# A change to a kernel

A Trainium2 kernel in raw Bass. Each change is traced through the code before it is run; then its result is given, and at the end why.

## The inputs

From the reference program:

~~~python
kernel_name = 'mk_flamingo_gated_d1_seqx_r4_30bc59'
~~~

The reference program's inputs, by name, type and shape:

~~~text
x: float32 [32, 112, 512]
ctx_2048: float32 [32, 375, 512]
mask_BxS2_bk0: bool [32, 375]
g_xattn: float32 [1]
g_ffn: float32 [1]
L0_ffn_Wg: float32 [512, 8]
L0_ffn_W: float32 [8, 512, 512]
L0_ffn_b: float32 [8, 512]
~~~

## The kernel

This version passes the check below. Parts that the changes do not touch are left out, as marked.

~~~python
from contextlib import ExitStack
import concourse.bass as bass
from concourse import mybir
F32 = mybir.dt.float32
F32R = mybir.dt.float32r
BF16 = mybir.dt.bfloat16
I32 = mybir.dt.int32
U32 = mybir.dt.uint32
U8 = mybir.dt.uint8
ALU = mybir.AluOpType
ACT = mybir.ActivationFunctionType
AX = mybir.AxisListType
P = 128
EPS = 1e-5
MASKED = -float(2**104)
TURN = 4
class Stage:
    def __init__(self, eng, name, shift):
        self.eng, self.reg = eng, eng.alloc_register(name)
        eng.reg_mov(self.reg, TURN + shift + 1)
    def number(self, j):
        return j.at + 1 if j.turn is None else self.eng.snap(self.reg)
    def begin(self, j):
        if j.turn is not None:
            self.eng.reg_add(self.reg, self.reg, 1)
class Count:
    def __init__(self, at, turn=None):
        self.at, self.turn = at, turn
    def plus(self, n):
        return Count(self.at + n, self.turn)
    def times(self, factor, more=0):
        if self.turn is None:
            return factor * self.at + more
        return self.turn * (factor * TURN) + (factor * self.at + more)
    def rounds(self, slots):
        if self.turn is None:
            return self.at // slots
        return self.turn * (TURN // slots) + self.at // slots
    def slot(self, slots):
        return self.at % slots
    def at_least(self, n):
        least = self.at if self.turn is None else TURN + self.at
        assert self.turn is None or least >= n
        return least >= n
    def within(self, n):
        return self.turn is not None or 0 <= self.at < n
def loop_end(last):
    return (last - 4) // TURN * TURN
def run(eng, first, last, body, loop_from=TURN):
    loop_to = loop_end(last)
    for n in range(first, loop_from):
        body(Count(n))
    with eng.Fori(loop_from // TURN, loop_to // TURN) as turn:
        for at in range(TURN):
            body(Count(at, turn))
    for n in range(loop_to, last):
        body(Count(n))
def build(nc, x, ctx, mask, g_attn, g_ffn, w_gate, w_exp, b_exp, out):
    B, S, D = x.shape
    M = ctx.shape[1]
    E = w_gate.shape[1]
    N = B * S
    KC = D // P
    MC = 3
    MP = M // MC
    SCALE = 1.0 / float(D) ** 0.5
    REGION = 4096
    TILES = (N + E * (P - 1)) // P
    TAIL = loop_end(B + 2)
    SNAP = TAIL - 2
    EARLY = -(-(SNAP * S - E * (P - 1)) // P) // TURN * TURN
    NO_TOKEN = N
    LIST = E * REGION + P
    FILL = 64
    assert M == MC * MP and MP <= P and REGION >= N + P and B % TURN == 0 and S < P
    assert TAIL + TURN == B and 2 * TURN < EARLY < TILES
    x_rows = x.rearrange("b s d -> (b s) d")
    mid = nc.dram_tensor("mid_rows", (N + 1, D), F32, kind="Internal").ap()
    mask_rows = nc.dram_tensor("mask_rows", (B, M), BF16, kind="Internal").ap()
    lst = nc.dram_tensor("token_list", (LIST, 4), F32, kind="Internal").ap()
    with ExitStack() as stack:
        def sb(name, shape, dt=F32):
            return stack.enter_context(nc.sbuf_tensor(name, shape, dt))
        def ps(name):
            return stack.enter_context(nc.psum_tensor(name, [P, 512], F32))
        def sem(name):
            return stack.enter_context(nc.semaphore(name))
        ident = sb("ident", [P, P])
        ones = sb("ones", [P, P])
        ones_bf = sb("ones_bf", [P, P], BF16)
        before = sb("before", [P, P], BF16)
# ... lines 92 to 102 left out
        w_raw = sb("w_raw", [P, 2, D])
        w_hi = sb("w_hi", [P, E * KC * D], F32R)
        w_lo = sb("w_lo", [P, E * KC * D], F32R)
        wg_sb = sb("wg_sb", [P, KC, E])
        b_part = [sb(f"b_part{i}", [E * KC, P], BF16) for i in range(3)]
        b_rows = sb("b_rows", [3 * E, D], BF16)
        mask_u8 = sb("mask_u8", [B, M], U8)
# ... lines 110 to 116 left out
        x_sb = sb("x_sb", [S, 4, D])
        ctx_sb = sb("ctx_sb", [P, 4, MC, D])
        xn = sb("xn", [S, D])
        xnT = sb("xnT", [P, KC, S])
        ctxT = sb("ctxT", [P, KC, M])
        pr = sb("pr", [S, M])
        prT = sb("prT", [MP, MC, S])
        x2 = sb("x2", [S, D])
        xn2 = sb("xn2", [S, D])
        b_raw, b_rest = xn2[0:E * KC, 0:P], [xn2[0:E * KC, (i + 1) * P:(i + 2) * P] for i in range(2)]
        xn2T = sb("xn2T", [P, KC, S])
        st1 = sb("st1", [S, 2, 6])
        mv1 = sb("mv1", [S, 2, 2])
# ... lines 130 to 179 left out
        read_ps = ps("read_ps")
        prob_ps = ps("prob_ps")
        xT_ps = ps("xT_ps")
        small_ps = ps("small_ps")
        lg_ps = small_ps[0:S, P:P + E]
        rank_ps = small_ps[0:S, P + E:P + 2 * E]
        valid_ps = small_ps[:, 256:256 + B]
        count_ps = prob_ps[0:1, MC * S:MC * S + E]
        row_ps = ctx_ps
        y_ps = score_ps
# ... lines 190 to 204 left out
        set_dve, any_ok, valid_mm, th_ok, gv_ok = (sem(n) for n in ("set_dve", "any_ok", "valid_mm", "th_ok", "gv_ok"))
        st1_ok, mv1_ok, ve1_ok, rs1_ok, nm1_ok, xn_ok = (
            sem(n) for n in ("st1_ok", "mv1_ok", "ve1_ok", "rs1_ok", "nm1_ok", "xn_ok"))
        xnT_mm, xnT_ok = sem("xnT_mm"), sem("xnT_ok")
        ctxT_mm = sem("ctxT_mm")
        ctxT_act, ctxT_dve = sem("ctxT_act"), sem("ctxT_dve")
        score_mm, max_ok, nbias_ok, pr_ok = sem("score_mm"), sem("max_ok"), sem("nbias_ok"), sem("pr_ok")
        prT_mm, prT_ok, read_mm = sem("prT_mm"), sem("prT_ok"), sem("read_mm")
        rinv_ok, rscale_ok, x2_ok = sem("rinv_ok"), sem("rscale_ok"), sem("x2_ok")
        st2_ok, mv2_ok, ve2_ok, rs2_ok, nm2_ok, xn2_ok, id_ok = (
            sem(n) for n in ("st2_ok", "mv2_ok", "ve2_ok", "rs2_ok", "nm2_ok", "xn2_ok", "id_ok"))
        xn2T_mm, xn2T_ok, lg_mm = sem("xn2T_mm"), sem("xn2T_ok"), sem("lg_mm")
        lmax_ok, lsh_ok, lsum_ok, key_ok, kmax_ok, hot_ok = (
            sem(n) for n in ("lmax_ok", "lsh_ok", "lsum_ok", "key_ok", "kmax_ok", "hot_ok"))
        linv_ok, scale_ok, rank_mm, acc_ok, posm_ok, posf_ok, pos_ok = (
            sem(n) for n in ("linv_ok", "scale_ok", "rank_mm", "acc_ok", "posm_ok", "posf_ok", "pos_ok"))
        count_mm, map_step, map_ok = sem("count_mm"), sem("map_step"), sem("map_ok")
        rnT_hi_ok = sem("rnT_hi_ok")
        take_ok, put_ok, rn_ok, rnT_mm, rnT_ok, y_mm, y_ok = (
            sem(n) for n in ("take_ok", "put_ok", "rn_ok", "rnT_mm", "rnT_ok", "y_mm", "y_ok"))
        CONSTS = 16
        block = stack.enter_context(nc.Block())
        @block.sync
        def _(sp):
            def load(j):
                sp.dma_start(x_sb[:, j.slot(4), :], x_rows[bass.ds(j.times(S), S), :]).then_inc(x_ld[j.slot(4)], 16)
                sp.dma_start(ctx_sb[0:MP, j.slot(4), :, :],
                             ctx[bass.ds(j.times(1), 1), :, :].rearrange("o (c p) d -> p (o c) d", c=MC)
                             ).then_inc(ctx_ld[j.slot(4)], 16)
            def load_mask(j):
                sp.dma_start(mask_row[:, j.slot(4), :], mask_rows[bass.ds(j.times(1), 1), :]
                             ).then_inc(mask_in[j.slot(4)], 16)
            def load_w(w):
                sp.dma_start(w_raw[:, w.slot(2), :], w_exp[bass.ds(w.times(P), P), :]).then_inc(w_ld[w.slot(2)], 16)
# ... lines 239 to 246 left out
            for j in range(4):
                load_mask(Count(j))
            sp.dma_start(wg_sb[:, :, :], w_gate.rearrange("(k p) e -> p k e", p=P)).then_inc(wg_ld, 16)
            sp.dma_start(b_raw, b_exp.rearrange("e (c f) -> (e c) f", f=P)).then_inc(b_ld, 16)
            load(Count(2))
# ... lines 252 to 260 left out
            sp.dma_start(mid[N:N + 1, :].rearrange("o (k p) -> o k p", p=P),
                         zeros[:, :].rearrange("o (k p) -> o k p", k=1).to_broadcast([1, KC, P])).then_inc(zero_st, 16)
            for i in range(3):
                sp.wait_ge(b_ok, (1, 3, 5)[i])
                sp.dma_start(b_rows[i * E:(i + 1) * E, :].rearrange("e (k p) -> e k p", p=P), b_part[i][:, :]
                             ).then_inc(b_mv, 16)
            def batch(i):
                if i.plus(2).within(B):
                    sp.wait_ge(w_lo_ok, i.times(1, 1))
                    load_w(i.plus(2))
                sp.wait_ge(x2_ok, i.times(1, 1))
                sp.dma_start(mid[bass.ds(i.times(S), S), :], x2[:, :]).then_inc(mid_st[i.slot(2)], 16)
                if i.plus(4).within(B):
                    load(i.plus(4))
                    load_mask(i.plus(4))
            run(sp, 0, B - 2, batch)
            def load_list(t):
                base = sp.value_load(tile_base[0:1, bass.ds(t.times(1), 1)], min_val=0, max_val=LIST - P)
                if t.at_least(4):
                    sp.wait_ge(take_ok, t.times(1, -3))
                sp.dma_start(li[:, bass.ds(t.times(1), 1), :].rearrange("p o c -> p (o c)"), lst[bass.ds(base, P), :]
                             ).then_inc(list_ld[t.slot(4)], 16)
# ... lines 283 to 300 left out
        def _(pool):
            pool.memset(ident[:, :], 0.0).then_inc(const, 1)
            pool.memset(ones_bf[:, :], 1.0).then_inc(const, 1)
            pool.memset(ones[:, :], 1.0).then_inc(const, 1)
# ... lines 305 to 307 left out
            pool.wait_ge(const, 6)
            pool.affine_select(out=ident[:, :], in_=ident[:, :], compare_op=ALU.not_equal, fill=1.0, base=0,
                               pattern=[[-1, P]], channel_multiplier=1).then_inc(const, 1)
            filing = Stage(pool, "filing", -2)
            gathering = Stage(pool, "gathering", 4)
            scattering = Stage(pool, "scattering", 0)
            def split(w):
                pool.tensor_tensor(w_lo[:, bass.ds(w.times(D), D)], w_raw[:, w.slot(2), :],
                                   w_hi[:, bass.ds(w.times(D), D)].bitcast(F32), ALU.subtract).then_inc(w_lo_ok, 1)
            def spread(j, mv, ve, rstd, shift, mv_ok, ve_ok, rs_ok, nm_ok, w=None):
                pool.wait_ge(mv_ok, j.times(1, 1))
                pool.tensor_tensor(ve[:, 0:1], mv[:, 1:2], eps[0:S, :], ALU.add).then_inc(ve_ok, 1)
                pool.tensor_tensor(ve[:, 1:2], mv[:, 0:1], minus[0:S, :], ALU.mult).then_inc(ve_ok, 1)
                pool.wait_ge(ve_ok, j.times(2, 2))
                pool.tensor_tensor(rstd, ve[:, 0:1], half[0:S, :], ALU.pow).then_inc(rs_ok, 1)
                if w is not None:
                    pool.wait_ge(w_ld[w.slot(2)], w.rounds(2) * 16 + 16)
                    pool.wait_ge(w_hi_ok, w.times(1, 1))
                pool.wait_ge(rs_ok, j.times(1, 1))
                pool.tensor_tensor(shift, ve[:, 1:2], rstd, ALU.mult).then_inc(nm_ok, 1)
            def stats1(j):
                a = j.slot(2)
                if j.at_least(2):
                    pool.wait_ge(xn_ok, j.times(1, -1))
                spread(j, mv1[:, a, :], ve1[:, a, :], ln1[:, a, 0:1], ln1[:, a, 1:2], mv1_ok, ve1_ok, rs1_ok, nm1_ok)
            def name(j):
                b = j.slot(4)
                if j.at_least(4):
                    pool.wait_ge(list_st[b], j.rounds(4) * 16)
                pool.tensor_copy(pay[:, b, 0:1], token_ids[0:S, bass.ds(j.times(1), 1)]).then_inc(id_ok, 1)
            def stats2(j):
                a, b = j.slot(2), j.slot(4)
                w = j.plus(1)
                spread(j, mv2[:, a, :], ve2[:, a, :], pay[:, b, 2:3], pay[:, b, 3:4], mv2_ok, ve2_ok, rs2_ok, nm2_ok,
                       w if w.within(B) else None)
                if w.within(B):
                    split(w)
            def file(j):
                now = filing.number(j)
                pool.wait_ge(pos_ok, now)
                pool.wait_ge(scale_ok, now)
                filing.begin(j)
                pool.indirect_dma_start(lst, bass.IndirectOffsetOnAxis(pos[:, j.slot(4):j.slot(4) + 1], 0),
                                        pay[:, j.slot(4), :], None).then_inc(list_st[j.slot(4)], 16)
# ... lines 352 to 379 left out
            def batch(i):
# ... lines 381 to 386 left out
                if i.plus(2).within(B):
                    stats1(i.plus(2))
                if i.turn is None and i.at == B + 1:
                    tile(Count(1))
                if i.plus(-2).within(B):
                    if i.plus(-2).at == 0 and i.turn is None:
                        pool.wait_ge(fill_st, 32)
                    file(i.plus(-2))
                if i.within(B):
                    name(i)
            def gather(t):
# ... lines 398 to 401 left out
                elif t.at == 0:
                    for s in range(2):
                        pool.wait_ge(mid_st[s], 16 * (SNAP // 2))
                if not t.at_least(4):
                    pool.wait_ge(read_mm, B - 3 + t.at)
                pool.wait_ge(take_ok, now)
                gathering.begin(t)
                source = mid[0:SNAP * S, :] if t.turn is None and t.at < 2 * TURN else mid
                pool.indirect_dma_start(rows[:, b, :], None, source,
                                        bass.IndirectOffsetOnAxis(take[:, b:b + 1], 0)).then_inc(row_ld[b], 16)
            def scatter(t):
                b = t.slot(4)
                now = scattering.number(t)
                pool.wait_ge(put_ok, now)
                pool.wait_ge(y_ok, now)
                scattering.begin(t)
                pool.indirect_dma_start(out, bass.IndirectOffsetOnAxis(put[:, b:b + 1], 0), res[:, b, :], None,
                                        bounds_check=N - 1, oob_is_err=False).then_inc(out_st[b], 16)
            def tile(i):
                if i.plus(4).within(TILES):
                    gather(i.plus(4))
                if i.within(TILES):
                    scatter(i)
            def batch_and_tiles(i):
                batch(i)
                at = i.at if i.turn is None else 0
                if at == B - 2:
                    tile(Count(-4))
                if at == B - 1:
                    tile(Count(-3))
                    tile(Count(-2))
                if at == B:
                    tile(Count(-1))
                    tile(Count(0))
            run(pool, -2, B + 2, batch_and_tiles)
            pool.wait_ge(zero_st, 16)
            for s in range(2):
                pool.wait_ge(mid_st[s], 16 * (B // 2))
            run(pool, 2, TILES, tile)
        @block.scalar
        def _(act):
            act.wait_ge(gate_ld, 32)
            act.activation(gate_th[:, :], gate_in[:, :], ACT.Tanh).then_inc(th_ok, 1)
            def ctx_part(j, k):
                act.wait_ge(ctxT_mm, j.times(4, k + 1))
                if k == 0 and j.at_least(1):
                    act.wait_ge(score_mm, j.times(1))
                act.activation(ctxT[:, k, :], ctx_ps[k % 2][:, 0:M], ACT.Copy).then_inc(ctxT_act, 1)
            def tile(t):
                act.wait_ge(rnT_mm, t.times(1, 1))
                if t.at_least(2):
                    act.wait_ge(y_mm, t.times(1, -1))
                act.activation(rnT_hi[:, t.slot(2), :], row_ps[t.slot(2)][:, :], ACT.Copy).then_inc(rnT_hi_ok, 1)
            def batch(i):
                j = i.plus(-2)
                w = i
                if i.turn is None and i.at >= B:
                    tile(Count(0 if i.at == B else 2))
                if w.within(B):
                    act.wait_ge(w_ld[w.slot(2)], w.rounds(2) * 16 + 16)
                if j.within(B):
                    act.wait_ge(lsh_ok, j.times(1, 1))
                    act.activation(lexp[:, :], lsh[:, j.slot(2), :], ACT.Exp,
                                   accum_out=lsum[:, j.slot(2):j.slot(2) + 1]).then_inc(lsum_ok, 1)
                if w.within(B):
                    act.activation(w_hi[:, bass.ds(w.times(D), D)], w_raw[:, w.slot(2), :], ACT.Copy).then_inc(w_hi_ok, 1)
                j = i.plus(2)
                if j.within(B):
                    ctx_part(j, 0)
                if i.turn is None and i.at == B:
                    tile(Count(1))
                j = i.plus(-1)
                if j.within(B):
                    act.wait_ge(xn2T_mm, j.times(1, 1))
                    if j.at_least(1):
                        act.wait_ge(lg_mm, j.times(1))
                    act.activation(xn2T[:, :, :].rearrange("p k s -> p (k s)"), xT_ps[:, 0:KC * S], ACT.Copy
                                   ).then_inc(xn2T_ok, 1)
                j = i.plus(2)
                if j.within(B):
                    ctx_part(j, 2)
                    ctx_part(j, 3)
                j = i.plus(1)
                if j.within(B):
                    a = j.slot(2)
                    act.wait_ge(nbias_ok, j.times(1, 1))
                    if j.at_least(1):
                        act.wait_ge(prT_mm, j.times(1))
                    if j.at_least(2):
                        act.wait_ge(rinv_ok, j.times(1, -1))
                    act.activation(pr[:, :], score_ps[a][0:S, 0:M], ACT.Exp, bias=nbias[:, a:a + 1], scale=SCALE,
                                   accum_out=psum_row[:, a:a + 1]).then_inc(pr_ok, 1)
                j = i.plus(2)
                if j.within(B):
                    act.wait_ge(xnT_mm, j.times(1, 1))
                    if j.at_least(1):
                        act.wait_ge(score_mm, j.times(1))
                    act.activation(xnT[:, :, :].rearrange("p k s -> p (k s)"), xT_ps[:, 0:KC * S],
                                   ACT.Copy).then_inc(xnT_ok, 1)
            run(act, -2, B + 2, batch)
            run(act, 3, TILES, tile)
        @block.vector
        def _(dve):
            dve.wait_ge(mask_ld, 16)
            dve.tensor_scalar(mask_add[:, :], mask_u8[:, :], -1.0, -MASKED, ALU.add, ALU.mult).then_inc(mask_ok, 1)
            dve.tensor_reduce(any_valid[:, :], mask_u8[:, :], AX.X, ALU.max).then_inc(mask_ok, 1)
            aggregating1 = Stage(dve, "aggregating1", 2)
            aggregating2 = Stage(dve, "aggregating2", -1)
            def stats1(j):
                a = j.slot(2)
                dve.wait_ge(x_ld[j.slot(4)], j.rounds(4) * 16 + 16)
                dve.bn_stats(st1[:, a, :], x_sb[:, j.slot(4), :]).then_inc(st1_ok, 1)
            def aggregate1(j):
                a = j.slot(2)
                now = aggregating1.number(j)
                if j.at_least(2):
                    dve.wait_ge(nm1_ok, j.times(1, -1))
                dve.wait_ge(st1_ok, now)
                aggregating1.begin(j)
                dve.bn_aggr(mv1[:, a, :], st1[:, a, :]).then_inc(mv1_ok, 1)
            def apply1(j):
                a = j.slot(2)
                dve.wait_ge(nm1_ok, j.times(1, 1))
                if j.at_least(1):
                    dve.wait_ge(xnT_mm, j.times(1))
                dve.tensor_scalar(xn[:, :], x_sb[:, j.slot(4), :], ln1[:, a, 0:1], ln1[:, a, 1:2],
                                  ALU.mult, ALU.add).then_inc(xn_ok, 1)
            def apply2(j):
                a, b = j.slot(2), j.slot(4)
                dve.wait_ge(nm2_ok, j.times(1, 1))
                if j.at_least(1):
                    dve.wait_ge(xn2T_mm, j.times(1))
                dve.tensor_scalar(xn2[:, :], x2[:, :], pay[:, b, 2:3], pay[:, b, 3:4],
                                  ALU.mult, ALU.add).then_inc(xn2_ok, 1)
            def set_up():
                dve.wait_ge(mask_ok, 2)
                dve.wait_ge(const, 11)
                dve.tensor_scalar(any_diag[:, :], ident[0:B, 0:B], any_valid[:, :], None, ALU.mult).then_inc(any_ok, 1)
                dve.wait_ge(b_ld, 16)
                dve.tensor_copy(b_part[0][:, :], b_raw).then_inc(b_ok, 1)
# ... lines 542 to 554 left out
            def residual(j):
                a = j.slot(2)
                if j.at_least(1):
                    before = j.plus(-1)
                    dve.wait_ge(mid_st[before.slot(2)], before.rounds(2) * 16 + 16)
                dve.wait_ge(rscale_ok, j.times(1, 1))
                dve.wait_ge(read_mm, j.times(1, 1))
                dve.scalar_tensor_tensor(x2[:, :], read_ps[0:S, :], rscale[:, a:a + 1], x_sb[:, j.slot(4), :],
                                         ALU.mult, ALU.add).then_inc(x2_ok, 1)
            def stats2(j):
                dve.wait_ge(x2_ok, j.times(1, 1))
                dve.bn_stats(st2[:, j.slot(2), :], x2[:, :]).then_inc(st2_ok, 1)
            def aggregate2(j):
                now = aggregating2.number(j)
                if j.at_least(2):
                    dve.wait_ge(nm2_ok, j.times(1, -1))
                dve.wait_ge(st2_ok, now)
                aggregating2.begin(j)
                dve.bn_aggr(mv2[:, j.slot(2), :], st2[:, j.slot(2), :]).then_inc(mv2_ok, 1)
            def choose(j, part):
                a = j.slot(2)
                if part == 0:
                    dve.wait_ge(lg_mm, j.times(1, 1))
                    dve.tensor_reduce(lmax[:, :], lg_ps, AX.X, ALU.max).then_inc(lmax_ok, 1)
                elif part == 1:
                    dve.wait_ge(lmax_ok, j.times(1, 1))
                    if j.at_least(2):
                        dve.wait_ge(lsum_ok, j.times(1, -1))
                    dve.tensor_scalar(lsh[:, a, :], lg_ps, lmax[:, :], None, ALU.subtract).then_inc(lsh_ok, 1)
                elif part == 2:
                    dve.wait_ge(lsh_ok, j.times(1, 1))
                    dve.scalar_tensor_tensor(key[:, :], lsh[:, a, :], 0.0, rev[0:S, :], ALU.is_ge, ALU.mult
                                             ).then_inc(key_ok, 1)
                elif part == 3:
                    dve.wait_ge(key_ok, j.times(1, 1))
                    dve.tensor_reduce(kmax[:, :], key[:, :], AX.X, ALU.max).then_inc(kmax_ok, 1)
                else:
                    dve.wait_ge(kmax_ok, j.times(1, 1))
                    dve.tensor_scalar(hot[:, a, :], key[:, :], kmax[:, :], None, ALU.is_equal).then_inc(hot_ok, 1)
            def place(j):
                a, b = j.slot(2), j.slot(4)
                dve.wait_ge(rank_mm, j.times(1, 1))
                dve.tensor_tensor(posm[:, :], rank_ps, hot[:, a, :], ALU.mult).then_inc(posm_ok, 1)
                dve.tensor_tensor(acc[0:S, :], acc[0:S, :], hot[:, a, :], ALU.add).then_inc(acc_ok, 1)
                dve.wait_ge(lsum_ok, j.times(1, 1))
                dve.reciprocal(linv[:, :], lsum[:, a:a + 1]).then_inc(linv_ok, 1)
                dve.wait_ge(posm_ok, j.times(1, 1))
                dve.tensor_reduce(pos_f[:, :], posm[:, :], AX.X, ALU.add).then_inc(posf_ok, 1)
                dve.wait_ge(id_ok, j.times(1, 1))
# ... lines 604 to 606 left out
                dve.wait_ge(posf_ok, j.times(1, 1))
                dve.tensor_copy(pos[:, b:b + 1], pos_f[:, :]).then_inc(pos_ok, 1)
            def take_rows(t):
                dve.wait_ge(list_ld[t.slot(4)], t.rounds(4) * 16 + 16)
                if t.at_least(4):
                    dve.wait_ge(row_ld[t.slot(4)], t.rounds(4) * 16)
                dve.tensor_copy(take[:, t.slot(4):t.slot(4) + 1],
                                li[:, bass.ds(t.times(1), 1), 0:1].rearrange("p o c -> p (o c)")).then_inc(take_ok, 1)
            def tile(i):
                t = i.plus(4)
                if t.within(TILES):
                    take_rows(t)
                t = i.plus(1)
                if t.within(TILES):
                    dve.wait_ge(rnT_mm, t.times(1, 1))
                    if t.at_least(2):
                        dve.wait_ge(y_mm, t.times(1, -1))
                    dve.wait_ge(rnT_hi_ok, t.times(1, 1))
                    dve.tensor_tensor(rnT_lo[:, t.slot(2), :], row_ps[t.slot(2)][:, :],
                                      rnT_hi[:, t.slot(2), :].bitcast(F32), ALU.subtract).then_inc(rnT_ok, 1)
                t = i.plus(2)
                if t.within(TILES):
                    dve.wait_ge(row_ld[t.slot(4)], t.rounds(4) * 16 + 16)
                    if t.at_least(2):
                        dve.wait_ge(rnT_mm, t.times(1, -1))
                    dve.tensor_scalar(rn[:, t.slot(2), :], rows[:, t.slot(4), :],
                                      li[:, bass.ds(t.times(1), 1), 2:3].rearrange("p o c -> p (o c)"),
                                      li[:, bass.ds(t.times(1), 1), 3:4].rearrange("p o c -> p (o c)"),
                                      ALU.mult, ALU.add).then_inc(rn_ok, 1)
                t = i
                if t.within(TILES):
                    b = t.slot(4)
                    if t.at_least(4):
                        dve.wait_ge(out_st[b], t.rounds(4) * 16)
                    dve.tensor_copy(put[:, b:b + 1], li[:, bass.ds(t.times(1), 1), 0:1].rearrange("p o c -> p (o c)")
                                    ).then_inc(put_ok, 1)
                    dve.wait_ge(y_mm, t.times(1, 1))
                    dve.scalar_tensor_tensor(res[:, b, :], y_ps[t.slot(2)][:, :],
                                             li[:, bass.ds(t.times(1), 1), 1:2].rearrange("p o c -> p (o c)"),
                                             rows[:, b, :], ALU.mult, ALU.add).then_inc(y_ok, 1)
            steps = [0]
            def step(ins):
                steps[0] += 1
                ins.then_inc(map_step, 1)
                dve.wait_ge(map_step, steps[0])
            def make_map(late, part):
                tiles = TILES - EARLY if late else EARLY
                first = EARLY if late else 0
                if part == 1:
                    dve.wait_ge(count_mm, late + 1)
                    step(dve.tensor_scalar(cnt_i[:, :], count_ps, float(P - 1) if late else 0.0, None, ALU.add))
                    step(dve.tensor_scalar(til_i[:, :], cnt_i[:, :], 7, None, ALU.arith_shift_right))
                    step(dve.tensor_copy(til[:, :], til_i[:, :]))
                    step(dve.tensor_tensor(jump[:, :], done[:, 1:E + 1], til[:, :], ALU.subtract))
                    step(dve.tensor_tensor(left[:, :], til[:, :], done[:, 0:E], ALU.subtract))
                elif part == 2:
                    step(dve.tensor_scalar(jump[:, :], jump[:, :], float(P), float(REGION), ALU.mult, ALU.add))
                    step(dve.tensor_tensor(cum3[:, :, :], upto[:, :, :], left[:, :].rearrange("o (f e) -> o f e", f=1).to_broadcast([1, E, E]), ALU.mult))
                    step(dve.tensor_reduce(cum[:, :], cum3[:, :, :], AX.X, ALU.add))
                    step(dve.tensor_tensor(past[:, 0:tiles, :], tile_no[:, 0:tiles, :],
                                           cum[:, :].rearrange("o (f e) -> o f e", f=1).to_broadcast([1, tiles, E]), ALU.is_ge))
                    step(dve.tensor_reduce(t_exp[:, 0:tiles], past[:, 0:tiles, :], AX.X, ALU.add))
                else:
                    step(dve.tensor_tensor(past_jump[:, 0:tiles, :], past[:, 0:tiles, :],
                                           jump[:, :].rearrange("o (f e) -> o f e", f=1).to_broadcast([1, tiles, E]), ALU.mult))
                    step(dve.tensor_reduce(t_jump[:, 0:tiles], past_jump[:, 0:tiles, :], AX.X, ALU.add))
                    step(dve.tensor_scalar(first_row[:, :], done[:, 0:1], float(P), None, ALU.mult))
                    step(dve.scalar_tensor_tensor(t_base[:, 0:tiles], tile_row[:, 0:tiles], first_row[:, :],
                                                  t_jump[:, 0:tiles], ALU.add, ALU.add))
                    dve.tensor_scalar(tile_base[:, first:first + tiles], t_base[:, 0:tiles], float(E * REGION), None,
                                      ALU.min).then_inc(map_ok, 1)
                    dve.tensor_scalar(tile_expert[:, first:first + tiles], t_exp[:, 0:tiles], float(E - 1), None,
                                      ALU.min).then_inc(map_ok, 1)
                    if not late:
                        step(dve.tensor_scalar(cum_cut[:, 1:E + 1], cum[:, :], float(EARLY), None, ALU.min))
                        step(dve.tensor_tensor(done[:, 0:E], cum_cut[:, 1:E + 1], cum_cut[:, 0:E], ALU.subtract))
            def batch_and_tiles(i):
                at = i.at if i.turn is None else 0
                batch(i)
                if at == TAIL:
                    make_map(0, 1)
                    make_map(0, 2)
                if at == TAIL + 1:
                    make_map(0, 3)
                if at == B - 2:
                    tile(Count(-4))
                if at == B - 1:
                    dve.wait_ge(w_lo_ok, B)
                    tile(Count(-3))
                    tile(Count(-2))
                if at == B:
                    tile(Count(0))
            def batch(i):
                read, gated, soon = i.plus(-1), i.plus(-2), i.plus(2)
                if read.within(B):
                    residual(read)
                if i.turn is None and i.at == B:
                    tile(Count(-1))
                if gated.within(B):
                    choose(gated, 0)
                if read.within(B):
                    stats2(read)
                if gated.within(B):
                    choose(gated, 1)
                if read.within(B):
                    aggregate2(read)
                if gated.within(B):
                    choose(gated, 2)
                    choose(gated, 3)
                if soon.within(B):
                    stats1(soon)
                if gated.within(B):
                    choose(gated, 4)
                if soon.within(B):
                    aggregate1(soon)
                j = i
                if j.within(B):
                    dve.wait_ge(prT_mm, j.times(1, 1))
                    if j.at_least(1):
                        dve.wait_ge(read_mm, j.times(1))
                    dve.tensor_copy(prT[:, :, :].rearrange("p c s -> p (c s)"), prob_ps[0:MP, 0:MC * S]
                                    ).then_inc(prT_ok, 1)
                if read.within(B):
                    apply2(read)
                j = i.plus(2)
                if j.within(B):
                    dve.wait_ge(ctxT_mm, j.times(4, 2))
                    if j.at_least(1):
                        dve.wait_ge(score_mm, j.times(1))
                    dve.tensor_copy(ctxT[:, 1, :], ctx_ps[1][:, 0:M]).then_inc(ctxT_dve, 1)
                if i.turn is None and i.at == B + 1:
                    tile(Count(1))
                if gated.within(B):
                    place(gated)
                if soon.within(B):
                    apply1(soon)
                j = i.plus(1)
                if j.within(B):
                    a = j.slot(2)
                    dve.wait_ge(score_mm, j.times(1, 1))
                    dve.tensor_reduce(nmax[:, a:a + 1], score_ps[a][0:S, 0:M], AX.X, ALU.max, negate=True
                                      ).then_inc(max_ok, 1)
                    dve.wait_ge(max_ok, j.times(1, 1))
                    if j.at_least(2):
                        dve.wait_ge(pr_ok, j.times(1, -1))
                    dve.tensor_scalar(nbias[:, a:a + 1], nmax[:, a:a + 1], SCALE, None, ALU.mult).then_inc(nbias_ok, 1)
                if i.turn is None and i.at == -1:
                    set_up()
                j = i
                if j.within(B):
                    a = j.slot(2)
                    dve.wait_ge(pr_ok, j.times(1, 1))
                    dve.reciprocal(rinv[:, a:a + 1], psum_row[:, a:a + 1]).then_inc(rinv_ok, 1)
                    dve.wait_ge(rinv_ok, j.times(1, 1))
                    dve.tensor_tensor(rscale[:, a:a + 1], rinv[:, a:a + 1], gv[0:S, bass.ds(j.times(1), 1)], ALU.mult
                                      ).then_inc(rscale_ok, 1)
            run(dve, -2, B + 2, batch_and_tiles)
            for n in range(2, 2 * TURN):
                tile(Count(n))
                if n < 5:
                    make_map(1, n - 1)
            run(dve, 2 * TURN, TILES, tile, loop_from=2 * TURN)
        @block.tensor
        def _(pe):
            def ctx_turn(j, k):
                if k == 0:
                    pe.wait_ge(ctx_ld[j.slot(4)], j.rounds(4) * 16 + 16)
                if k == 0 and j.at_least(1):
                    pe.wait_ge(ctxT_act, j.times(3, -1))
                if k == 1 and j.at_least(1):
                    pe.wait_ge(ctxT_act, j.times(3))
                if k == 2:
                    pe.wait_ge(ctxT_act, j.times(3, 1))
                if k == 3:
                    pe.wait_ge(ctxT_dve, j.times(1, 1))
                for c in range(MC):
                    last = pe.transpose(ctx_ps[k % 2][:, c * MP:(c + 1) * MP],
                                        ctx_sb[0:MP, j.slot(4), c, k * P:(k + 1) * P], ident[0:MP, 0:MP])
                last.then_inc(ctxT_mm, 1)
            def x_turn(j):
                pe.wait_ge(xn_ok, j.times(1, 1))
                if j.turn is not None or j.at - 2 >= 1:
                    pe.wait_ge(xn2T_ok, j.times(1, -2))
                for k in range(KC):
                    last = pe.transpose(xT_ps[:, k * S:(k + 1) * S], xn[:, k * P:(k + 1) * P],
                                        ident[0:S, 0:S])
                last.then_inc(xnT_mm, 1)
            def x2_turn(j):
                pe.wait_ge(xn2_ok, j.times(1, 1))
                pe.wait_ge(xnT_ok, j.times(1, 3) if j.turn is not None else min(j.at + 3, B))
                for k in range(KC):
                    last = pe.transpose(xT_ps[:, k * S:(k + 1) * S], xn2[:, k * P:(k + 1) * P],
                                        ident[0:S, 0:S])
                last.then_inc(xn2T_mm, 1)
            def scores(j):
                a = j.slot(2)
                pe.wait_ge(xnT_ok, j.times(1, 1))
                pe.wait_ge(ctxT_act, j.times(3, 3))
                pe.wait_ge(ctxT_dve, j.times(1, 1))
                if j.at_least(2):
                    pe.wait_ge(pr_ok, j.times(1, -1))
                for k in range(KC):
                    pe.matmul(score_ps[a][0:S, 0:M], xnT[:, k, :], ctxT[:, k, :], start=(k == 0), stop=False)
                pe.wait_ge(mask_in[j.slot(4)], j.rounds(4) * 16 + 16)
                pe.matmul(score_ps[a][0:S, 0:M], ones_bf[0:1, 0:S], mask_row[0:1, j.slot(4), :],
                          start=False, stop=True).then_inc(score_mm, 1)
            def ranks(j):
                a = j.slot(2)
                pe.wait_ge(hot_ok, j.times(1, 1))
                pe.wait_ge(acc_ok, j.times(1, 1))
                pe.matmul(rank_ps, ones_bf[:, 0:S], acc[:, :], start=True, stop=False)
                pe.matmul(rank_ps, before[0:S, 0:S], hot[:, a, :], start=False, stop=True).then_inc(rank_mm, 1)
            def read_out(j, c):
                a = j.slot(2)
                if c == 0:
                    pe.wait_ge(prT_ok, j.times(1, 1))
                    if j.at_least(1):
                        pe.wait_ge(x2_ok, j.times(1))
                last = pe.matmul(read_ps[0:S, :], prT[:, c, :], ctx_sb[0:MP, j.slot(4), c, :],
                                 start=(c == 0), stop=(c == MC - 1))
                if c == MC - 1:
                    last.then_inc(read_mm, 1)
            def tile(i):
                if i.turn is None and i.at == 0:
                    pe.wait_ge(map_ok, 2)
                if i.within(TILES):
                    expert = pe.value_load(tile_expert[0:1, bass.ds(i.times(1), 1)], min_val=0, max_val=E - 1)
                t = i.plus(1)
                if t.within(TILES):
                    a = t.slot(2)
                    pe.wait_ge(rn_ok, t.times(1, 1))
                    if t.at_least(2):
                        pe.wait_ge(rnT_ok, t.times(1, -1))
                    for k in range(KC):
                        last = pe.transpose(row_ps[a][:, k * P:(k + 1) * P], rn[:, a, k * P:(k + 1) * P], ident[:, :])
                    last.then_inc(rnT_mm, 1)
                t = i
                if t.within(TILES):
                    a = t.slot(2)
                    pe.wait_ge(rnT_ok, t.times(1, 1))
                    if t.at_least(2):
                        pe.wait_ge(y_ok, t.times(1, -1))
                    for k in range(KC):
                        chunk = bass.ds(expert * (KC * D) + k * D, D)
                        hi, lo = rnT_hi[:, a, k * P:(k + 1) * P], rnT_lo[:, a, k * P:(k + 1) * P]
                        pe.matmul(y_ps[a][:, :], hi, w_hi[:, chunk], start=(k == 0), stop=False)
                        pe.matmul(y_ps[a][:, :], lo, w_hi[:, chunk], start=False, stop=False)
                        pe.matmul(y_ps[a][:, :], hi, w_lo[:, chunk], start=False, stop=False)
                    pe.matmul(y_ps[a][:, :], b_pick[:, bass.ds(expert, 1), :].rearrange("q o p -> q (o p)"), b_rows[:, :],
                              start=False, stop=True).then_inc(y_mm, 1)
            def count():
                pe.matmul(count_ps, ones_bf[0:S, 0:1], acc[0:S, :], start=True, stop=True).then_inc(count_mm, 1)
            def batch(i):
                if i.turn is None and i.at == B:
                    pe.wait_ge(w_lo_ok, B)
                    pe.wait_ge(pick_ok, 4)
                    pe.wait_ge(b_mv, 48)
                    tile(Count(0))
                if i.turn is None and i.at == B + 1:
                    tile(Count(1))
                scored, now, turned, gated = i.plus(1), i, i.plus(2), i.plus(-1)
                if scored.within(B):
                    scores(scored)
                if now.within(B):
                    pe.wait_ge(pr_ok, now.times(1, 1))
                    if now.at_least(1):
                        pe.wait_ge(prT_ok, now.times(1))
                    if i.turn is None and i.at == TAIL:
                        pe.wait_ge(acc_ok, SNAP + 1)
                        count()
                    if i.turn is None and i.at == TAIL + 1:
                        pe.wait_ge(map_step, 1)
                    for c in range(MC):
                        last = pe.transpose(prob_ps[0:MP, c * S:(c + 1) * S], pr[:, c * MP:(c + 1) * MP],
                                            ident[0:S, 0:S])
                    last.then_inc(prT_mm, 1)
                if turned.within(B):
                    ctx_turn(turned, 0)
                    ctx_turn(turned, 1)
                if i.plus(-2).within(B):
                    ranks(i.plus(-2))
                if now.within(B):
                    read_out(now, 0)
                if gated.within(B):
                    x2_turn(gated)
                if turned.within(B):
                    ctx_turn(turned, 2)
                    ctx_turn(turned, 3)
                if now.within(B):
                    read_out(now, 1)
                if gated.within(B):
                    pe.wait_ge(xn2T_ok, gated.times(1, 1))
                    if gated.at_least(1):
                        pe.wait_ge(posm_ok, gated.times(1))
                    for k in range(KC):
                        last = pe.matmul(lg_ps, xn2T[:, k, :], wg_sb[:, k, :], start=(k == 0), stop=(k == KC - 1))
                    last.then_inc(lg_mm, 1)
                if turned.within(B):
                    x_turn(turned)
                if now.within(B):
                    read_out(now, 2)
                if i.turn is None and i.at == B - 1:
                    tile(Count(-1))
            pe.wait_ge(const, 7)
            for n in range(-2, 0):
                batch(Count(n))
            pe.wait_ge(any_ok, 1)
            pe.matmul(valid_ps, ones[0:B, :], any_diag[:, :], start=True, stop=True).then_inc(valid_mm, 1)
            pe.wait_ge(const, CONSTS - 3)
            pe.wait_ge(wg_ld, 16)
            pe.wait_ge(gv_ok, 1)
            run(pe, 0, B + 2, batch)
            tile(Count(2))
            pe.wait_ge(acc_ok, B + 1)
            count()
            for t in range(3, 2 * TURN):
                tile(Count(t))
            pe.wait_ge(map_ok, 4)
            run(pe, 2 * TURN, TILES, tile, loop_from=2 * TURN)
_INS = ["x", "ctx_2048", "mask_BxS2_bk0", "g_xattn", "g_ffn", "L0_ffn_Wg", "L0_ffn_W", "L0_ffn_b"]
def kernel(**inputs):
    import numpy as _np
    import concourse.bacc as _bacc
    from concourse import mybir as _mybir
    from concourse.bass_utils import run_bass_kernel_spmd as _run
    nc = _bacc.Bacc("TRN2", target_bir_lowering=False, num_devices=1)
    arrays, args = {}, []
    for name in _INS:
        a = _np.ascontiguousarray(inputs[name])
        if name == "L0_ffn_W":
            a = a.reshape(-1, a.shape[-1])
        arrays[f"in_{name}"] = a
        args.append(nc.dram_tensor(f"in_{name}", a.shape, _mybir.dt.from_np(a.dtype), kind="ExternalInput").ap())
    b, s, d = inputs["x"].shape
    out = nc.dram_tensor("out_rows", (b * s, d), _mybir.dt.float32, kind="ExternalOutput").ap()
    build(nc, *args, out)
    r = _run(nc, [arrays], core_ids=[0])
    return r.results[0]["out_rows"].reshape(b, s, d)
~~~

## The check

Each version is built for the chip and then run in the instruction-level simulator with its race detector on. The run must end, and the outputs must be finite and agree with the reference within bounds. A version can fail by a data race, a semaphore race, a deadlock, NaN or inf, wrong values, a read of memory that it has not written, or a refusal by the build. The simulator fills memory that was never written with NaN and refuses most reads of bytes that still belong to an earlier tile. The race detector takes semaphore waits and drains, with what follows from them, as order. Queue order serves between TensorE's matmuls and transposes, except in the row-tile case below; on another engine it does not order a compute instruction's write after an earlier compute instruction's read, whatever the distance. It also counts as data races, when nothing orders them, two engines on one PSUM bank and 32-partition quadrant, reads included; two matmuls from different row tiles of one tiling mode into one bank and quadrant; and two Pool instructions in which different Q7 cores both read or both write the same 16 partitions, the cores being counted from each operand's start partition. A wait on an engine's compute instruction covers its earlier compute instructions. Most reads of SBUF or PSUM bytes last written under another tensor's name are refused, padding included.

## Change 1, to the kernel above

~~~diff
--- before.py
+++ after.py
@@ -465,6 +465,13 @@
                                    accum_out=lsum[:, j.slot(2):j.slot(2) + 1]).then_inc(lsum_ok, 1)
                 if w.within(B):
                     act.activation(w_hi[:, bass.ds(w.times(D), D)], w_raw[:, w.slot(2), :], ACT.Copy).then_inc(w_hi_ok, 1)
+                j = i
+                if j.within(B):
+                    act.wait_ge(prT_mm, j.times(1, 1))
+                    if j.at_least(1):
+                        act.wait_ge(read_mm, j.times(1))
+                    act.activation(prT[:, :, :].rearrange("p c s -> p (c s)"), prob_ps[0:MP, 0:MC * S], ACT.Copy
+                                   ).then_inc(prT_ok, 1)
                 j = i.plus(2)
                 if j.within(B):
                     ctx_part(j, 0)
@@ -719,13 +726,6 @@
                     choose(gated, 4)
                 if soon.within(B):
                     aggregate1(soon)
-                j = i
-                if j.within(B):
-                    dve.wait_ge(prT_mm, j.times(1, 1))
-                    if j.at_least(1):
-                        dve.wait_ge(read_mm, j.times(1))
-                    dve.tensor_copy(prT[:, :, :].rearrange("p c s -> p (c s)"), prob_ps[0:MP, 0:MC * S]
-                                    ).then_inc(prT_ok, 1)
                 if read.within(B):
                     apply2(read)
                 j = i.plus(2)
@@ -783,14 +783,23 @@
                     last = pe.transpose(ctx_ps[k % 2][:, c * MP:(c + 1) * MP],
                                         ctx_sb[0:MP, j.slot(4), c, k * P:(k + 1) * P], ident[0:MP, 0:MP])
                 last.then_inc(ctxT_mm, 1)
-            def x_turn(j):
-                pe.wait_ge(xn_ok, j.times(1, 1))
-                if j.turn is not None or j.at - 2 >= 1:
-                    pe.wait_ge(xn2T_ok, j.times(1, -2))
+            def x_turn_and_gate(j, gated):
+                if gated.within(B):
+                    pe.wait_ge(xn2T_ok, gated.times(1, 1))
+                    if gated.at_least(1):
+                        pe.wait_ge(posm_ok, gated.times(1))
+                if j.within(B):
+                    pe.wait_ge(xn_ok, j.times(1, 1))
                 for k in range(KC):
-                    last = pe.transpose(xT_ps[:, k * S:(k + 1) * S], xn[:, k * P:(k + 1) * P],
-                                        ident[0:S, 0:S])
-                last.then_inc(xnT_mm, 1)
+                    if gated.within(B):
+                        gate = pe.matmul(lg_ps, xn2T[:, k, :], wg_sb[:, k, :], start=(k == 0), stop=(k == KC - 1))
+                    if j.within(B):
+                        turn = pe.transpose(xT_ps[:, k * S:(k + 1) * S], xn[:, k * P:(k + 1) * P],
+                                            ident[0:S, 0:S])
+                if gated.within(B):
+                    gate.then_inc(lg_mm, 1)
+                if j.within(B):
+                    turn.then_inc(xnT_mm, 1)
             def x2_turn(j):
                 pe.wait_ge(xn2_ok, j.times(1, 1))
                 pe.wait_ge(xnT_ok, j.times(1, 3) if j.turn is not None else min(j.at + 3, B))
@@ -894,15 +903,7 @@
                     ctx_turn(turned, 3)
                 if now.within(B):
                     read_out(now, 1)
-                if gated.within(B):
-                    pe.wait_ge(xn2T_ok, gated.times(1, 1))
-                    if gated.at_least(1):
-                        pe.wait_ge(posm_ok, gated.times(1))
-                    for k in range(KC):
-                        last = pe.matmul(lg_ps, xn2T[:, k, :], wg_sb[:, k, :], start=(k == 0), stop=(k == KC - 1))
-                    last.then_inc(lg_mm, 1)
-                if turned.within(B):
-                    x_turn(turned)
+                x_turn_and_gate(turned, gated)
                 if now.within(B):
                     read_out(now, 2)
                 if i.turn is None and i.at == B - 1:
~~~

### Trace

1. Hunks in order.
- ACT `batch`: adds, after `w_hi`, the copy of `prob_ps[0:MP, 0:MC * S]` to `prT`, with waits on `prT_mm` and `read_mm` and an increment of `prT_ok`.
- DVE `batch`: removes the same copy, with its waits `prT_mm >= j+1` and `read_mm >= j`.
- PE: `x_turn` becomes `x_turn_and_gate(j, gated)`, interleaving matmuls into `lg_ps` (bank of `small_ps`) with transposes into `xT_ps`. The wait `xn2T_ok, j-1` becomes `gated.times(1, 1)`.
- PE `batch`: the gate block and the `x_turn` call are replaced by one call.

2. Legality of the ACT copy. The input is fp32 PSUM and the output is the same `prT` tile in SBUF, which ScalarE may read and write. `prT_ok` has one incrementer, ACT, once per batch, so PE's `prT_ok >= i+1` keeps its meaning. No new name appears. This closes at once.

3. Does the moved copy stop ACT for ever? At i=0, ACT issues `w_hi` for w=0, then needs `prT_mm >= 1`. PE batch(0) produces that after `pr_ok >= 1`, which ACT gave in batch(-1), and after `scores(1)`, which needs `xnT_ok >= 2` and `ctxT_act >= 6`, both from ACT batch(-1). The `gv_ok` wait on PE hangs on set-up, partly left out, and on `th_ok`, which is ACT's first instruction.

At a middle trip i=10, ACT needs `prT_mm >= 11` and `read_mm >= 10`. PE's `scores(11)` needs ACT's outputs for batch 11, from ACT batch(9). `read_mm` 10 is the end of PE batch(9), whose `xn_ok >= 12` comes from DVE batch(9). Before that copy, ACT's `lsh_ok >= 9` needs DVE `choose(8, 1)`, after `lg_mm >= 9` from PE batch(9). DVE batch(10) needs from ACT `lsum_ok` 9 and, through Pool's `spread`, `w_hi_ok` 11; both are issued before the copy. No cycle shows. At i=B and B+1, `j.within(B)` is false and no copy is issued.

4. `x_turn_and_gate`. With j=i+2, the old wait was `xn2T_ok >= i` for i>=1; the new one is `gated.times(1, 1)` = i whenever 0 <= i-1 < B. At i=-2, -1, 0, `gated` is out of range and no xn2 transpose has filled `xT_ps`, so dropping the wait agrees with the old condition. At i=1 both ask for 1. At i=B-2 through B only the gate part matters, and at B+1 neither branch issues.

Can the interleaving break accumulation? `lg_ps` and `xT_ps` are different PSUM tensors of one bank each. The Trainium skill states that a first matmul clears has-written bits only over its own bank and the quadrants written, so the transposes leave the gate group's bits alone. The rank group in `small_ps` has ended earlier in the PE stream.

Does the earlier `xn_ok >= i+3` delay `lg_mm` into a cycle? It comes from `apply1(i+2)` in DVE batch(i), which needs `lg_mm >= i-1` and `rank_mm >= i-1`, both already issued. `lg_mm` i is needed only in DVE batch(i+1). The waits `posm_ok` and `xn2T_ok` still stand before the first gate matmul, so `small_ps` is written after DVE's earlier rank read.

5. `prT` itself. ACT overwrites it after `read_mm >= j`, so PE's earlier read-out has finished; PE reads it after `prT_ok >= i+1`. PE overwrites `prob_ps` only after `prT_ok >= i`, which is now ACT's completion. That pair is ordered.

6. Who else uses the bank of `prob_ps`? `count_ps = prob_ps[0:1, MC * S:MC * S + E]`, partition 0, quadrant 0 of the same bank. PE writes it with `count()` at i=TAIL, ahead of the prob transposes of TAIL. DVE reads it in `make_map(0, 1)`: `dve.wait_ge(count_mm, late + 1)`, then `tensor_scalar(cnt_i, count_ps, ...)`. TAIL = loop_end(B+2) = B-4, from the assertion, so this is a printed tail trip, and `make_map(0, 1)` follows DVE `batch(TAIL)`.

Before the change DVE itself made the prT copy of TAIL in that batch, so both reads were on one engine, and its `prT_mm >= TAIL+1` put PE's transposes before the count read.

7. Is the count read still ordered after PE's transposes of TAIL? DVE `place(TAIL-2)` waits `rank_mm >= TAIL-1`; that matmul is issued in PE batch(TAIL) after the prob transposes. A wait on an engine's compute instruction covers its earlier compute instructions, so PE's writes are ordered. This half survives the removed wait.

8. Is the count read ordered against ACT's copy of TAIL? ACT reads `prob_ps[0:MP, ...]`, quadrant 0 included, once `prT_mm >= TAIL+1`. List what DVE waits on in batch(TAIL) that ACT gives:
- `lsum_ok >= TAIL-1`: before the copy in ACT's stream.
- `pr_ok >= TAIL+1`: from ACT batch(TAIL-1).
- `nm2_ok` through Pool, resting on `w_hi_ok >= TAIL+1`: issued before the copy.
What PE gives DVE there: `score_mm >= TAIL+2`, `ctxT_mm >= 4(TAIL+2)+2`, `rank_mm >= TAIL-1`, `xnT_mm >= TAIL+2`. In PE batch(TAIL) these precede `read_out(now, 0)`, the first instruction waiting for `prT_ok >= TAIL+1`; the last is from batch(TAIL-1). None carries the ACT copy.

The other direction: ACT's copy waits only `prT_mm` and `read_mm >= TAIL`, and neither follows the count read. PE's `map_step >= 1` wait comes at TAIL+1 and orders only later writes. So an ACT read and a DVE read of one bank and quadrant are unordered. The Trainium skill says that a ScalarE read with a VectorE read on one bank and quadrant raises a collision, disjoint columns included. The race detector counts reads too.

9. Left-out lines: parts of `place` and Pool's `batch` are not printed; the printed waits show no route from `prT_ok` of TAIL to DVE before the count read. The second count is different: it follows PE's wait for `prT_ok` B, so ACT's last copy is before that DVE read.

10. Weighing. The interleaved gate, the `prT` buffer and the deadlock search close. What stays open is `count_ps` sharing quadrant 0 of the `prob_ps` bank, now read by DVE while ACT may be reading that bank in batch TAIL. The forecast is a data race of the PSUM bank kind.

Verdict before the run: it fails with a data race (chance of passing: 6 in 100).

### Result

The version failed with a data race.

~~~text
PsumBankConflict: PSUM bank conflict (core 0): DVE READ(prob_ps) and the earlier Activation READ(prob_ps) both use PSUM bank 5, partitions 0-31, and nothing orders them: the earlier instruction is Activation instruction #262 and engine DVE is only synchronized with Activation instructions through #261.
Prior Instruction I-1658 : ACT Activation wait:S[read_mm]>=28 out=[dt.float32@prT_set:[[336, 125], [1, 336]]] in=[dt.float32@prob_ps_set:[[512, 125], [1, 336]], 0, 1, 0] func=ActivationFunctionType.Copy  update:S[prT_ok]++1
Current Instruction I-2368 : DVE TensorScalarPtr wait:S[count_mm]>=1 out=[dt.int32@cnt_i_set:[[8, 1], [1, 8]]] in=[dt.float32@prob_ps_set+336:[[512, 1], [1, 8]], 0] op0=AluOpType.add reverse0=False op1=AluOpType.bypass reverse1=False apply_transpose=False is_tensor_scalar_addr=False is_scalar_tensor_tensor=False is_tensor_tensor_scan=False negate_second_output=False  update:S[map_step]++1
~~~

## Trying a fix

Step 8 found it: I-1658 is ACT's `prT` copy of TAIL = 28 (#262), I-2368 DVE's `count_ps` read, both on bank 5, partitions 0-31; DVE is ordered only through #261. A DVE wait for `prT_ok` 29 is missing. The second count is already covered by PE's wait.

~~~diff
--- before.py
+++ after.py
@@ -661,4 +661,6 @@
                 first = EARLY if late else 0
                 if part == 1:
+                    if not late:
+                        dve.wait_ge(prT_ok, TAIL + 1)
                     dve.wait_ge(count_mm, late + 1)
                     step(dve.tensor_scalar(cnt_i[:, :], count_ps, float(P - 1) if late else 0.0, None, ALU.add))
~~~

Copy TAIL now ends before the early count read, while copy TAIL+1 stays behind PE's `map_step` wait. The new wait closes no cycle: copy TAIL needs `prT_mm` 29 and `read_mm` 28, and neither needs the map. The next `prT_ok` increment follows this wait through `map_step`. The late read follows PE's `prT_ok` B wait. The main risk is a second fault among later batches or left-out tensor placements, which the first stop would have hidden. Chance of passing: 88 in 100.

The patched version passed the check.

The run confirms that waiting for `prT_ok` 29 before the early count read closes the pair and hides no second fault in this check; it was not run on a chip. The patch cures the fault with no more order than it needs. It gives up only the overlap of ACT's copy of batch 28 with the start of the first map, and the moved copy and the interleaved gate both stay.

## Why change 1 failed

The check counts two engines on one PSUM bank and quadrant as a race, reads included. The Trainium skill's PSUM page has the same rule and reports error 1004 and wrong data where such reads overlap, so a chip run of the failing version is at risk too (not run). Before the change both reads were DVE instructions, so no two engines met; the change moved one of them to ACT.

The trace in hindsight. The forecast was right. Step 8 decided it, with the shared bank that step 6 found.

Two false statements, neither bearing on the result. Step 1 writes the old wait as "`xn2T_ok, j-1`"; the code has `j.times(1, -2)`, so j-2, as step 4 then uses. Step 4 says "`lg_mm` i is needed only in DVE batch(i+1)"; ACT batch(i+1) also waits `lg_mm >= i` before copying `xn2T`.

Step 8's list of PE waits omits `read_mm`, `lg_mm` and `xn2T_mm`, which do not carry the copy either. Step 9 left the unseen parts of `place` and Pool's `batch` open; the message settles that they add no order between the two reads.

To carry over. When a PSUM read moves to another engine, list every access to the same bank and quadrant by an engine other than the new one, through any tensor view, and find the waits that order each against the moved read; sharing an engine may have been the only protection.
